# A change to a kernel

A Trainium2 kernel in Tile. Each change is traced through the code before it is run; then its result is given, and at the end why.

## The inputs

From the reference program:

~~~python
kernel_name = 'mk_adaln_ffn_d2_seqx_r4_e2e80c'
~~~

The reference program's inputs, by name, type and shape:

~~~text
x: float32 [32, 64, 1024]
cond_512: float32 [32, 128]
L0_cond_weights: float32 [4, 64, 64, 3]
L0_cond_biases: float32 [4, 64]
L0_cond_mod_w: float32 [4, 64, 128]
L0_cond_mod_b: float32 [4, 64]
L0_ffn_A: float32 [64, 16, 1024]
L0_ffn_B: float32 [64, 1024, 16]
L0_ffn_Wr: float32 [64, 1024]
L1_cond_weights: float32 [4, 64, 64, 3]
L1_cond_biases: float32 [4, 64]
L1_cond_mod_w: float32 [4, 64, 128]
L1_cond_mod_b: float32 [4, 64]
L1_ffn_qweight: int32 [128, 1024]
L1_ffn_scales: float32 [1024, 1]
L1_ffn_zeros: float32 [1024, 1]
L1_ffn_bias: float32 [1024]
~~~

## The kernel

This version passes the check below. Parts that the changes do not touch are left out, as marked.

~~~python
from contextlib import ExitStack, nullcontext
import concourse.bass as bass
import concourse.tile as tile
from concourse import mybir
from concourse.masks import make_identity
from concourse._compat import with_exitstack
F32 = mybir.dt.float32
I32 = mybir.dt.int32
F32R = mybir.dt.float32r
AF = mybir.ActivationFunctionType
ALU = mybir.AluOpType
AX = mybir.AxisListType
P = 128
C = 64
NL = 4
KT = 3
B = 32
NP = B // 2
L = 1024
HL = L // 2
HQ = HL // 2 + 1
NC = L // P
H = 512
E = 64
R = 16
TOPK = 16
PACK = 8
QW = L + 2
QC = QW // 3
SCALING = 2.0
EPS = 1e-8 * C * KT
LOW = -3.0e38
NT = 7
NB = 9
CHUNKS = ((0, 18), (18, 41), (41, 64))
AW = E + E * R
BITS = 12
RADIX = float(1 << BITS)
YD, YO, YE = HQ, 3 * HQ, 4 * HQ + 1
XD, XE, Y, FW = L + 4, 3 * HQ - 1, YE + 4 * P, 8 * P
O_XE = 2 * XD
O_Y = O_XE + 2 * XE
O_FW = O_Y + 2 * Y
CV = O_FW + 2 * FW
@with_exitstack
def adaln_ffn_kernel(ctx: ExitStack, tc: tile.TileContext, t, out: bass.AP):
    nc = tc.nc
    PS = bass.MemoryType.PSUM
    const = ctx.enter_context(tc.tile_pool(name="const", bufs=1))
    dram = ctx.enter_context(tc.tile_pool(name="dram", bufs=1, space=bass.MemoryType.DRAM))
    wk = ctx.enter_context(tc.tile_pool(name="wk", bufs=2))
    wts = ctx.enter_context(tc.tile_pool(name="wts", bufs=1))
    tok = ctx.enter_context(tc.tile_pool(name="tok", bufs=2))
    tiny = ctx.enter_context(tc.tile_pool(name="tiny", bufs=1))
    cps = ctx.enter_context(tc.tile_pool(name="cps", bufs=3, space=PS))
    mps = ctx.enter_context(tc.tile_pool(name="mps", bufs=1, space=PS))
    fps = ctx.enter_context(tc.tile_pool(name="fps", bufs=4, space=PS))
    halves = [slice(0, C), slice(C, P)]
    def cpst(name):
        return cps.tile([P, H], F32, tag="cps", name=name)
    def mpst(name):
        return mps.tile([P, H], F32, tag="mps", name=name)
    def fpst(name):
        return fps.tile([P, H], F32, tag="fps", name=name)
    ident = const.tile([P, P], F32, name="ident")
    make_identity(nc, ident)
    cv = const.tile([P, CV], F32, name="cv")
    cw = const.tile([P, NL, KT, P], F32, name="cw")
    cu = const.tile([P, KT, P], F32, name="cu")
    tw = const.tile([P, 2, 2, C], F32, name="tw")
    iw = const.tile([P, 6, 2, C], F32, name="iw")
    w3p = const.tile([P, 2, C], F32, name="w3p")
    c0 = const.tile([P, 3, P], F32, name="c0")
    sty0 = const.tile([P, B], F32, name="sty0")
    al0 = const.tile([P, B], F32, name="al0")
    be0 = const.tile([P, B], F32, name="be0")
    al1 = const.tile([P, B], F32, name="al1")
    al2 = const.tile([P, B], F32, name="al2")
    alp = const.tile([P, NL, NP], F32, name="alp")
    bep = const.tile([P, NL, NP], F32, name="bep")
    styp = const.tile([P, NP], F32, name="styp")
    rows = const.tile([B, 2, C], F32, name="rows")
    re = const.tile([P, 2, 2, P], F32, name="re")
    xg = const.tile([P, NP, 2, 8], F32, name="xg")
    eps = const.tile([P, 1], F32, name="eps")
    condT = const.tile([P, B], F32, name="condT")
    x1d = dram.tile([NP, P, 4, L // 4], F32, name="x1d")
    x1e = dram.tile([NP, P, 2, XE], F32, name="x1e")
    hgd = dram.tile([NP, P, L], F32, name="hgd")
    rowd = dram.tile([2, B, 2, C], F32, name="rowd")
    red = dram.tile([2, NP, 2, 2, 2, C], F32, name="red")
    def xdv(n):
        return cv[:, (n % 2) * XD : (n % 2 + 1) * XD]
    def xev(n):
        o = O_XE + (n % 2) * XE
        return cv[:, o : o + XE]
    def yv(n):
        o = O_Y + (n % 2) * Y
        return cv[:, o : o + Y]
    def fwv(n):
        o = O_FW + (n % 2) * FW
        return cv[:, o : o + FW]
    def tokens(tag, name, dt=F32R):
        return tok.tile([P, NC, P], dt, tag=tag, name=name, bufs=1 if tag == "td" else 2)
    def block(k, shape, dt, name):
        return wts.tile(shape, dt, tag=f"w{k}", name=name)
    def high(src, name):
        v = wk.tile([P, H], I32, tag="hi", name=name, bufs=2)[:, : src.shape[1]]
        nc.vector.tensor_scalar(
            v, src.bitcast(I32), BITS, BITS, ALU.logical_shift_right, ALU.logical_shift_left
        )
        return v.bitcast(F32)
    done, tbl, outers = {}, {}, {}
    WHOLE = (0, 1)
    def zeros_once():
        nc.vector.memset(eps, EPS)
        nc.gpsimd.memset(cw.rearrange("p b c d -> p (b c d)"), 0.0)
        nc.gpsimd.memset(cu.rearrange("p c d -> p (c d)"), 0.0)
        for v in (tw, iw):
            nc.gpsimd.memset(v.rearrange("p a b c -> p (a b c)"), 0.0)
        nc.gpsimd.memset(w3p[C:, 1], 0.0)
        nc.gpsimd.memset(re.rearrange("p a b c -> p (a b c)"), 0.0)
        nc.gpsimd.memset(c0.rearrange("p c d -> p (c d)"), 0.0)
    def factors(i, *rooms):
        used = [0 for _ in rooms]
        def tmp(*shape):
            n = 1
            for s in shape:
                n *= s
            k = next(k for k, v in enumerate(rooms) if used[k] + n <= v.shape[1])
            v = rooms[k][:, used[k] : used[k] + n]
            used[k] += n
            if len(shape) == 2:
                v = v.rearrange("p (a b) -> p a b", a=shape[0])
            if len(shape) == 3:
                v = v.rearrange("p (a b c) -> p a b c", a=shape[0], b=shape[1])
            return v
# ... lines 138 to 188 left out
                done["blur"] = nc.gpsimd.tensor_copy(
                    iw[hs, o : o + len(k), o], t0[hs, 1 + k[0] : 2 + k[-1] : 2]
                )
# ... lines 192 to 207 left out
        ps = cpst(f"w2t{i}")
# ... lines 209 to 218 left out
        def bib(l):
            return bi[:, l : l + 1].to_broadcast([P, B])
# ... lines 221 to 232 left out
        for h, hs in enumerate(halves):
# ... lines 234 to 239 left out
            )
        yield
        tm, cst = tmp(B), tmp(B)
        for l, src in ((2, be[:, 1]), (3, tm)):
            ps = mpst(f"cs{i}_{l}")[:, :B]
            for k in range(KT):
                nc.tensor.matmul(ps, cw[:, l, k], src, start=(k == 0), stop=(k == KT - 1))
            dst = tm if l == 2 else cst
            nc.vector.scalar_tensor_tensor(dst, ps, 8.0, al[:, l], ALU.mult, ALU.mult)
            nc.vector.tensor_tensor(dst, dst, be[:, l], ALU.add)
            if l == 2:
                yield
        last_rows(i, 1, cst)
        nc.sync.dma_start(rowd[i], rows)
        yield
    def last_rows(i, k, v):
        ps = mpst(f"rows{i}_{k}")
        nc.tensor.transpose(ps[:B, :C], v[:C], ident[:C, :C])
        nc.scalar.copy(rows[:, k], ps[:B, :C])
        if i == 0:
            ps = fpst(f"rows{i}_{k}b")[:, : 4 * C].rearrange("p (n c) -> p n c", n=4)
            for n in range(4):
                nc.tensor.matmul(
                    ps[:, n],
                    ident[:B, n : n + 1].to_broadcast([B, P]),
                    rows[:, k],
                    start=True,
                    stop=True,
                )
            for p in WHOLE:
                if k == 0:
                    tbl[i, p] = wk.tile([P, 2, 2, C], F32, tag="tbl", name=f"tbl{i}_{p}", bufs=3)
                nc.scalar.copy(tbl[i, p][:, :, k], ps[:, 2 * p : 2 * p + 2])
    def split_weights(raw, w, ks, into, name):
        for k in ks:
            ws = block(k, [P, 3, w], F32R, f"{name}{k}")
            for c in range(0, w, H):
                cs = slice(c, min(c + H, w))
                h = high(raw[k][:, cs], f"{name}h{k}_{c}")
                nc.gpsimd.tensor_tensor(ws[:, 1, cs], raw[k][:, cs], h, ALU.subtract)
                nc.scalar.copy(ws[:, 0, cs], h)
            nc.vector.scalar_tensor_tensor(
                ws[:, 2], ws[:, 1], -RADIX, ws[:, 0], ALU.mult, ALU.add
            )
            into.append(ws)
    def load_a():
        raw = []
        wr = t["wrT"].rearrange("(s q) e -> s q e", q=NC)
        av = t["aT"].rearrange("(s q) f -> s q f", q=NC)
        for n, (a, b) in enumerate(((0, 3), (3, 6), (6, 8))):
            r = block(5 + n, [P, 3, AW], F32, f"araw{n}")
            nc.gpsimd.dma_start(r[:, : b - a, :E], wr[:, a:b])
            nc.gpsimd.dma_start(r[:, : b - a, E:], av[:, a:b])
            raw += [r[:, j] for j in range(b - a)]
        return raw
    def load_b(ks, into):
        for k in ks:
            r = cv[:, k * L : (k + 1) * L]
            nc.sync.dma_start(r, t["bm"][k * P : (k + 1) * P])
            into.append(r)
    def load_q():
        qw = wk.tile([P, L], I32, tag="w4", name="qw", bufs=3)
        nc.sync.dma_start(qw, t["qweight"])
        return qw
    def unpacked(qw):
        wq = []
        for j in range(PACK):
            if j % 3 == 0:
                w = block(j // 3, [P, 3, QW], F32R, f"wq{j}")
            v = w[:, j % 3]
            nc.gpsimd.memset(v[:, 0:1].bitcast(F32), 1.0)
            nc.gpsimd.memset(v[:, 1:2].bitcast(F32), 0.0)
            for c in range(2):
                nib = wk.tile([P, H], I32, tag="hi", name=f"nib{j}_{c}", bufs=2)
# ... lines 314 to 327 left out
    def ends(i, lo, hi, room, behind=()):
# ... lines 329 to 332 left out
        def tmp(w):
            v = room[:, used[0] : used[0] + n * w].rearrange("p (n w) -> p n w", w=w)
            used[0] += n * w
            return v
        def scaled(dst, ps, l):
            a = alp[:, l, lo:hi].unsqueeze(2).to_broadcast([P, n, dst.shape[2]])
            b = bep[:, l, lo:hi].unsqueeze(2).to_broadcast([P, n, dst.shape[2]])
            nc.vector.tensor_tensor(dst, ps, a, ALU.mult)
            eng.tensor_tensor(dst, dst, b, ALU.add)
        def sides(v):
            return v.rearrange("p n (s w) -> p n s w", s=2)
        xe = tmp(14)
# ... lines 345 to 347 left out
        behind = iter(behind)
        def next_behind():
            v = next(behind, None)
            return tc.issue_after(v.ins) if v else nullcontext()
# ... lines 352 to 357 left out
        ps = mpst(f"ye{g}")[:, : n * 10].rearrange("p (n w) -> p n w", w=10)
# ... lines 359 to 367 left out
        ps = mpst(f"ue{g}")[:, : n * 18].rearrange("p (n w) -> p n w", w=18)
# ... lines 369 to 380 left out
        yield
        def blur(dst, v, count):
            m = sides(tmp(2 * count))
            eng.tensor_tensor(dst, v[..., 0:count], v[..., 3 : 3 + count], ALU.add)
            eng.tensor_tensor(m, v[..., 1 : 1 + count], v[..., 2 : 2 + count], ALU.add)
            nc.vector.scalar_tensor_tensor(dst, m, 3.0, dst, ALU.mult, ALU.add)
        ze = tmp(16)
        nc.gpsimd.memset(ze[:, :, 0:1], 0.0)
        nc.gpsimd.memset(ze[:, :, 15:16], 0.0)
        blur(sides(ze[:, :, 1:15]), sides(ue), 7)
        ve = tmp(16)
        nc.gpsimd.memset(ve[:, :, 0:2], 0.0)
        nc.gpsimd.memset(ve[:, :, 14:16], 0.0)
        ps = mpst(f"ve{g}")[:, : n * 12].rearrange("p (n w) -> p n w", w=12)
        for k in range(KT):
            nc.tensor.matmul(
                sides(ps), cw[:, 2, k], sides(ze)[..., k : k + 6], start=(k == 0), stop=(k == KT - 1)
            )
        with next_behind():
            scaled(ve[:, :, 2:14], ps, 2)
        bt = sides(tmp(10))
        blur(bt, sides(ve), 5)
        if i == 1:
            yield
        ps = mpst(f"re{g}")[:, : n * 4].rearrange("p (n w) -> p n w", w=4)
        for k in range(KT):
            nc.tensor.matmul(
                sides(ps), cw[:, 3, k], bt[..., k : k + 3 : 2], start=(k == 0), stop=(k == KT - 1)
            )
        rp = tmp(4)
        with next_behind():
            scaled(rp, ps, 3)
        if i == 1:
            yield
        ps = mpst(f"rt{g}")
        nc.tensor.transpose(ps[: 4 * n, :P], rp.rearrange("p n w -> p (n w)"), ident)
        rt = room[: 4 * n, used[0] : used[0] + P]
        done["re"] = nc.scalar.copy(rt, ps[: 4 * n, :P])
        if lo == 0 and i == 0:
            outers[0] = rt
        for w in range(2):
            nc.sync.dma_start(
                red[i, lo:hi, :, :, 1 - w].rearrange("n s h c -> (n s) h c"),
                rt[w : 4 * n : 2].rearrange("q (h c) -> q h c", h=2),
            )
    def tables(i, p):
        v = tbl[i, p] = wk.tile([P, 2, 2, C], F32, tag="tbl", name=f"tbl{i}_{p}", bufs=3)
        nc.sync.dma_start(
            v.rearrange("p a b c -> p (a b c)"),
            rowd[i, 2 * p : 2 * p + 2].rearrange("a b c -> (a b c)").partition_broadcast(P),
        )
    def outer_outputs(i, p):
        v = re[:, p % 2].rearrange("p h c -> p (h c)")
        for s, row in enumerate((slice(0, 1), slice(P - 1, P))):
            nc.sync.dma_start(v[row], red[i, p, s : s + 1].rearrange("s h v c -> s (h v c)"))
    def composed1(i, p):
        r = wk.tile([P, 2, 2, C], F32, tag="r3", name=f"r3_{i}_{p}", bufs=1)
        for h in range(2):
            n = 2 * p + h
            nc.vector.scalar_tensor_tensor(
                r[:, :, h],
                w3p,
                al2[:, n : n + 1],
                tbl[i, p][:, h, 0].unsqueeze(1).to_broadcast([P, 2, C]),
                ALU.mult,
                ALU.mult,
            )
        ps = (fpst if i == 1 and p > 2 else mpst)(f"g{i}_{p}")
        for k in range(2):
            nc.tensor.matmul(
                ps[:, k * P : (k + 2) * P],
                tw[:, k].rearrange("p a b -> p (a b)"),
                r.rearrange("p a b c -> p (a b c)"),
                start=(k == 0),
                stop=(k == 1),
                skip_group_check=True,
            )
        g = wk.tile([P, 3, 2, C], F32, tag="g", name=f"gs{i}_{p}", bufs=1)
        v = ps[:, : 3 * P].rearrange("p (k h c) -> p k h c", k=3, h=2)
        for h in range(2):
            n = 2 * p + h
            nc.scalar.activation(g[:, :, h], v[:, :, h], AF.Copy, scale=al1[:, n : n + 1])
        return g
    def composed2(i, p, g):
        ps = mpst(f"f{i}_{p}")
# ... lines 466 to 468 left out
        for m, (e, n, k) in enumerate(steps):
            v = gv[:, 0::2] if k == 0 else gv[:, 1:2]
            done["f"] = nc.tensor.matmul(
                pv[:, n : n + 2 - k],
                iw[:, e].rearrange("p a b -> p (a b)"),
                v,
                start=(m == 0),
                stop=(m == len(steps) - 1),
                skip_group_check=True,
            )
        pv = ps.rearrange("p (n h c) -> p n h c", n=4, h=2)
        fw = []
        for h in range(2):
            f = fwv(h)
            once = i == 0 and p == 0
            f8 = f[:, : 8 * C].rearrange("p (k c) -> p k c", c=C)
            nc.scalar.copy(f8[:, 0::2], pv[:, :, h])
            copy = nc.vector.tensor_copy if once else nc.scalar.copy
            copy(f8[:C, 1::2], pv[C:, :, h])
            copy(f8[C:, 1:7:2], pv[:C, 1:, h])
            v = f[:, : 4 * P].rearrange("p (a two b) -> p a two b", two=2, b=P)
            (nc.vector if once else nc.gpsimd).tensor_tensor(
                f[:, 4 * P : 6 * P].rearrange("p (a b) -> p a b", b=P),
                v[:, :, 0],
                v[:, :, 1],
                ALU.add,
            )
            done["sum"] = nc.gpsimd.tensor_tensor(
                f[:, 6 * P :], f[:, : 2 * P], f[:, 2 * P : 4 * P], ALU.add
            )
            fw.append(f)
        return fw
    def clear(i):
        for n in range(2):
            if i == 0:
                nc.gpsimd.memset(xdv(n)[:, 0 : L + 3 : L + 2], 0.0)
            nc.gpsimd.memset(fwv(n)[C:, NT * C : 8 * C], 0.0)
    def clear_y(ys):
        for y in ys:
            nc.gpsimd.memset(y[:, YO : YO + HQ + 1 : HQ], 0.0)
    def load_x(i, n):
        if i == 0:
            xd = xdv(n)
            src = t["x"][n // 2, halves[n % 2], :]
            nc.sync.dma_start(xd[:C, 2 : L + 2], src)
            done["x"] = nc.sync.dma_start(xd[C:, 1 : L + 1], src)
            return xd[:, 2 : L + 3 : 4], xd[:, 0 : L + 1 : 4], xd[:, 4 : L + 1 : 4]
        for f in range(2):
            nc.sync.dma_start(xev(n)[halves[f]], x1e[n // 2, halves[n % 2], f, :])
    def differences(n, mid, before, behind):
        xe = xev(n)
        s = sty0[:, n : n + 1]
        nc.scalar.activation(xe[:, :HQ], mid, AF.Copy, scale=s)
        nc.vector.scalar_tensor_tensor(
            xe[:, 2 * HQ - 1 :], before, s, xe[:, :HQ], ALU.mult, ALU.subtract
        )
        done["xe"] = nc.vector.scalar_tensor_tensor(
            xe[:, HQ : 2 * HQ - 1], behind, s, xe[:, : HQ - 1], ALU.mult, ALU.subtract
        )
    def modulated(n):
        nc.scalar.activation(
            xdv(n)[:, : 3 * P], c0.rearrange("p a b -> p (a b)"), AF.Copy, scale=sty0[:, n : n + 1]
        )
    def first(i, n, y):
        a = al0[:, n : n + 1]
        xe = xev(n)
        w = c0 if i == 0 else xdv(n)[:, : 3 * P].rearrange("p (a b) -> p a b", a=3)
        mid = cpst(f"c{i}_{n}_1")[:, :HQ]
        nc.tensor.matmul(mid, w[:, 1], xe[:, :HQ], start=True, stop=True)
        yt = wk.tile([P, HQ], F32, tag="yt", name=f"yt{i}_{n}", bufs=2)
        nc.scalar.activation(yt, mid, AF.Identity, bias=be0[:, n : n + 1], scale=a)
        yb, yo = y[:, :HQ], y[:, YO : YO + HQ + 1]
        for q, w_, d, o in ((0, HQ, yb, 2 * HQ - 1), (2, HQ - 1, yo[:, 1:HQ], HQ)):
            ps = cpst(f"c{i}_{n}_{q}")[:, :w_]
            done["c"] = nc.tensor.matmul(ps, w[:, q], xe[:, o : o + w_], start=True, stop=True)
            nc.vector.scalar_tensor_tensor(d, ps, a, yt[:, :w_], ALU.mult, ALU.add)
        nc.vector.memset(yb[:C, 0:1], 0.0)
        nc.vector.memset(yb[C:, HQ - 1 : HQ], 0.0)
        d = y[:, YD:YO].rearrange("p (a b) -> p a b", a=2)
        for k in range(2):
            nc.vector.tensor_tensor(d[:, k], yo[:, k : k + HQ], yb, ALU.subtract)
        e = y[:, YE:].rearrange("p (a two b) -> p a two b", a=2, two=2)
        for k in range(2):
            nc.gpsimd.tensor_tensor(
                e[:, :, k], d[:, :, 2 * k : 2 * k + HQ - 2 : 2], d[:, :, 1 : HQ - 1 : 2], ALU.subtract
            )
        return y
    def rest(i, n, y, f):
        p, h = n // 2, n % 2
        whole = i == 0 and p in WHOLE
        key = f"x{i}_{p}"
        if h == 0:
            th = tokens("th", f"th{key}", F32 if whole else F32R)
            toks[key] = [th] if whole else [th, tokens("tl", f"tl{key}")]
        hs = halves[h]
        th = toks[key][0][:, :, hs]
        both = wk.tile([P, 4 * HQ], F32, tag="rt", name=f"rt{i}_{n}", bufs=1)
        def w(k):
            return f[:, k * P : (k + 1) * P]
        d = y[:, YD:YO].rearrange("p (a b) -> p a b", a=2)
        ps = cpst(f"r{i}_{n}_0")
        for j in range(2):
            for k in range(2):
                nc.tensor.matmul(
                    ps[:, j * P : (j + 1) * P],
                    y[:, j + k : j + k + 2 * P - 1 : 2],
# ... lines 575 to 578 left out
        for j in range(2):
            nc.tensor.matmul(
                ps[:, (2 + j) * P : (3 + j) * P],
                d[:, j, 1 : HQ - 1 : 2],
                w(6 + j),
                start=True,
                stop=True,
            )
        m = both[:, H : H + 2 * P]
        done["m"] = nc.vector.tensor_tensor(
            m.rearrange("p (q c) -> p q c", c=C),
            ps[:, 2 * P :].rearrange("p (q c) -> p q c", c=C),
            tbl[i, p][:, h, 1].unsqueeze(1).to_broadcast([P, 4, C]),
            ALU.add,
        )
        nc.vector.tensor_tensor(
            both[:, :H].rearrange("p (i q b) -> p i q b", q=2, i=2),
            ps[:, : 2 * P].rearrange("p (i b) -> p i b", i=2).unsqueeze(2).to_broadcast([P, 2, 2, P]),
            m.rearrange("p (q b) -> p q b", q=2).unsqueeze(1).to_broadcast([P, 2, 2, P]),
            ALU.add,
        )
        ps = (fpst if i == 1 and p > 0 else cpst)(f"r{i}_{n}_1")
        for j in range(4):
            q, k = j % 2, j // 2
            done["r"] = nc.tensor.matmul(
                ps[:, j * P : (j + 1) * P],
                y[:, YE + (2 * q + k) * P : YE + (2 * q + k + 1) * P],
                w(q + 2 * k),
                start=True,
                stop=True,
            )
        def shape(v):
            return v.rearrange("p (k c) -> p k c", c=C)
        if whole:
            done["r0"] = nc.vector.tensor_tensor(th, shape(ps), shape(both[:, :H]), ALU.add)
            return
        nc.vector.tensor_tensor(ps, ps, both[:, :H], ALU.add)
        nc.vector.copy_predicated(
            ps.rearrange("p (j c) -> p j c", j=4)[:, 0::3],
            ident[:, 0 : P : P - 1].bitcast(I32).unsqueeze(2).to_broadcast([P, 2, P]),
            re[:, p % 2, h].unsqueeze(1).to_broadcast([P, 2, P]),
        )
        split(ps, shape, th, toks[key][1][:, :, hs], f"h{i}_{p}_{h}")
        if i == 0 and h == 1:
            scaled_low(toks[key][1])
    def outer(p):
        th = toks[f"x0_{p}"][0]
        for s, row in enumerate((0, P - 1)):
            for v in range(2):
                if p in outers:
                    src = outers[p][4 * p + 2 * s + 1 - v :][:1]
                    src = src.rearrange("a (h c) -> a h c", h=2)
                else:
                    src = red[0, p, s : s + 1, :, v]
                nc.sync.dma_start(
                    th[row : row + 1, (NC - 2) * s + v].rearrange("a (h c) -> a h c", h=2), src
                )
    def split(ps, shape, hi, lo, name):
        h = shape(high(ps, name))
        nc.vector.tensor_tensor(lo, shape(ps), h, ALU.subtract)
        nc.scalar.copy(hi, h)
    def scaled_low(v):
        v = v.rearrange("p a b -> p (a b)")
        nc.scalar.activation(v, v, AF.Copy, scale=RADIX)
    toks = {}
    def crossed(key):
        if key in toks and len(toks[key]) == 2:
            td = tokens("td", f"td{key}")
            done["td"] = nc.gpsimd.tensor_tensor(
                *(v.rearrange("p a b -> p (a b)") for v in (td, *toks[key])), ALU.subtract
            )
            toks[key].append(td)
    def at(k):
        return k ^ 1
    def product(chunk, key, ws, order, limbs, ks=range(NC), first=0, last=NC - 1):
        banks, cols = chunk
        n = len(toks[key])
        for l in limbs:
            if l < n:
                for k in ks:
                    w = ws[k]
                    if n > 1:
                        w = w[:, l]
                    nc.tensor.matmul(
                        banks[l == 2],
                        toks[key][l][:, order(k)],
                        w[:, cols],
                        start=(k == first and l != 1),
                        stop=(k == last and l in (2, min(n, 2) - 1)),
                    )
    Q, D = (0, 1), (2,)
    def layer0(p, ws):
        hs = wk.tile([P, AW], F32, tag="w4", name=f"hs{p}", bufs=3)
        key = f"x0_{p}"
        whole = p in WHOLE
        def joined(col, w, qd):
            dst = hs[:, col : col + w]
            if whole:
                nc.scalar.copy(dst, qd[0])
                return
            nc.scalar.activation(dst, qd[0], AF.Copy, scale=1.0 + 1.0 / RADIX)
            nc.vector.scalar_tensor_tensor(dst, qd[1], -1.0 / RADIX, dst, ALU.mult, ALU.add)
        ga = tiny.tile([P, E], F32, tag="ga", name=f"ga_{p}")
        def gates():
            s0 = hs[:, :E]
            m0 = tiny.tile([P, 8], F32, tag="m0", name=f"m0_{p}")
            m1 = tiny.tile([P, 8], F32, tag="m1", name=f"m1_{p}")
            s1 = tiny.tile([P, E], F32, tag="s1", name=f"s1_{p}")
            s2 = tiny.tile([P, E], F32, tag="s2", name=f"s2_{p}")
# ... lines 688 to 691 left out
            nm = tiny.tile([P, 1], F32, tag="nm", name=f"nm_{p}")
            nc.vector.tensor_scalar_mul(nm, m0[:, 0:1], -1.0)
            ex = tiny.tile([P, E], F32, tag="ex", name=f"ex_{p}")
            nc.scalar.activation(ex, s0, AF.Exp, bias=nm)
            su = tiny.tile([P, 1], F32, tag="su", name=f"su_{p}")
# ... lines 697 to 700 left out
        def gated(c):
            a, b = CHUNKS[c]
            v = hs[:, E + a * R : E + b * R].rearrange("p (e r) -> p e r", r=R)
            g = ga[:, a:b].unsqueeze(2).to_broadcast([P, b - a, R])
            nc.gpsimd.tensor_tensor(v, v, g, ALU.mult)
        def chunk(c):
            a, b = CHUNKS[c]
            w = (b - a) * R + (E if c == 0 else 0)
            col = a * R + (E if c > 0 else 0)
            banks = [fpst(f"h{p}_{c}_{j}")[:, :w] for j in range(1 if whole else 2)]
            return banks, slice(col, col + w)
        def done_with(c, ch):
            product(ch, key, ws, at, D)
            joined(ch[1].start, ch[1].stop - ch[1].start, ch[0])
        if whole:
            three = [chunk(c) for c in range(3)]
            ks = (2, 3, 4, 5, 0, 1, 6, 7) if p == 0 else tuple(range(NC))
            for n, k in enumerate(ks):
                for ch in three:
                    product(ch, key, ws, at, Q, (k,), ks[0], ks[-1])
                if n in (1, 2, 4, 5, 6):
                    yield
            for c, ch in enumerate(three):
                done_with(c, ch)
                if c == 0:
                    gates()
            yield
            for c in range(3):
                gated(c)
            nc.sync.dma_start(hgd[p], hs[:, E:])
            return
        two = []
        for c in range(2):
            two.append(chunk(c))
            product(two[c], key, ws, at, Q)
            yield
        for c in range(2):
            done_with(c, two[c])
# ... lines 739 to 749 left out
    def load_h(p):
        hg = wk.tile([P, L], F32, tag="w4", name=f"hg{p}", bufs=3)
        nc.sync.dma_start(hg, hgd[p])
        return hg
    def turned_h(p, hg):
        whole = p in WHOLE
        key = f"h{p}"
        th = tokens("th", f"th{key}", F32 if whole else F32R)
# ... lines 758 to 766 left out
            def d(v):
                return v[:, ks].rearrange("p a b -> p (a b)")
# ... lines 769 to 775 left out
    def load_residual(p):
        if p in WHOLE:
            v = tokens("tl", f"xres{p}", F32).rearrange("p a b -> p (a b)")
        elif p < NP - 1:
            v = cv[:, O_Y + Y : O_Y + Y + L]
        elif p < NP:
            v = wk.tile([P, L], F32, tag="w4", name="xres", bufs=3)
        else:
            return
        nc.sync.dma_start(v, t["x"][p])
        residual[p] = v
    def layer0b(p, ws):
        whole = p in WHOLE
        key = f"h{p}"
        xres = residual.pop(p)
        x1 = wk.tile([P, L], F32, tag="w4", name=f"x1_{p}", bufs=3)
        x4 = x1.rearrange("p (f j) -> p j f", f=4)
        def banks(c):
            return [fpst(f"o{p}_{c}_{j}") for j in range(1 if whole else 2)]
        def joined(c, qd):
            cs = slice(c * H, (c + 1) * H)
            v = xres[:, cs]
            if not whole:
                nc.vector.scalar_tensor_tensor(v, qd[1], -SCALING / RADIX, v, ALU.mult, ALU.add)
            nc.vector.scalar_tensor_tensor(
                x4[:, c * P : (c + 1) * P],
                qd[0].rearrange("p (j f) -> p j f", f=4),
                SCALING if whole else SCALING * (1.0 + 1.0 / RADIX),
                v.rearrange("p (j f) -> p j f", f=4),
                ALU.mult,
                ALU.add,
            )
# ... lines 808 to 829 left out
        dd = wk.tile([P, 4 * HQ], F32, tag="rt", name=f"dd{p}", bufs=1)
# ... lines 831 to 842 left out
    def load_x1(p):
        if p < NP:
            v = wk.tile([P, L], F32, tag="w4", name=f"xb_{p}", bufs=3)
            nc.sync.dma_start(v, x1d[p].rearrange("p f j -> p (f j)"))
            residual[NP + p] = v
    def with_bias(p, aux):
        if p < NP:
            o = residual[p] = wk.tile([P, L], F32, tag="w4", name=f"o1_{p}", bufs=3)
            nc.gpsimd.tensor_tensor(
                o.rearrange("p (j f) -> p j f", f=4),
                residual.pop(NP + p).rearrange("p (f j) -> p j f", f=4),
                aux[:, 2].rearrange("p (j f) -> p j f", f=4),
                ALU.add,
            )
    def layer1(p, wq, aux):
        o = residual.pop(p)
        for c in range(3):
# ... lines 860 to 862 left out
            for j, half in enumerate(toks[f"x1_{p}"]):
# ... lines 864 to 871 left out
                if j == 0:
                    yield
            if c == 2:
                with_bias(p + 1, aux)
            a = 2 if c == 0 else 0
            cs = slice(c * QC + a - 2, (c + 1) * QC - 2)
            if c == 0:
                nrs = tiny.tile([P, 1], F32, tag="nrs", name=f"nrs{p}")
                nc.vector.tensor_scalar_mul(nrs, ps[:, 0:1], -1.0)
                nc.vector.scalar_tensor_tensor(o, aux[:, 1], nrs, o, ALU.mult, ALU.add)
            s = wk.tile([P, QC], F32, tag="yt", name=f"sc{p}_{c}", bufs=2)[:, : QC - a]
            nc.vector.tensor_tensor(s, ps[:, a:], aux[:, 0, cs], ALU.mult)
            nc.gpsimd.tensor_tensor(o[:, cs], o[:, cs], s, ALU.add)
            yield
        nc.sync.dma_start(out[p], o)
    todo = [(i, p) for i in range(2) for p in range(NP)]
    LAST = NP - 4
    xin, ys, gs, fw = {}, {}, {}, {}
    def load(k, h=None):
        if k < len(todo):
            i, p = todo[k]
            for h in range(2) if h is None else (h,):
                xin.setdefault(k, []).append(load_x(i, 2 * p + h))
    def tables_of(k):
        if k < len(todo):
            tables(*todo[k])
    def outer_of(k):
        if k < len(todo):
            outer_outputs(*todo[k])
    def begin(k):
        if k < len(todo):
            i, p = todo[k]
            for h in range(2):
                if i == 0:
                    differences(2 * p + h, *xin[k][h])
                else:
                    modulated(2 * p + h)
    def compose(k):
        if k < len(todo):
            gs[k] = composed1(*todo[k])
    def conv(k, h, y=None):
        if k < len(todo):
            i, n = todo[k][0], 2 * todo[k][1] + h
            y = yv(n) if y is None else y
            ys.setdefault(k, []).append(first(i, n, y))
            if i == 1:
                load(k + 1, h)
    def weights(k):
        if k < len(todo):
            fw[k] = composed2(*todo[k], gs.pop(k))
    def later(k, h):
        if k < len(todo):
            i, p = todo[k]
            rest(i, 2 * p + h, ys[k][h], fw[k][h])
    def run(g):
        for _ in g:
            pass
    nc.sync.dma_start(condT, t["condT"])
    zeros_once()
    set0 = factors(0, *(block(k, [P, 3 * AW], F32, f"room{k}") for k in range(2)))
    next(set0)
    clear(0)
    room4 = block(4, [P, 3 * AW], F32, "room4")
    y1 = [room4[:, h * Y : (h + 1) * Y] for h in range(2)]
    clear_y([yv(0), yv(1)] + y1)
    load(0)
    with tc.issue_after(done["x"].ins):
        for s, c in enumerate((0, L - 8)):
            nc.sync.dma_start(xg[:, :, s], t["x"][:, :, c : c + 8].rearrange("n p w -> p n w"))
    for _ in range(2):
        next(set0)
    with tc.issue_after(done["blur"].ins):
        begin(0)
        compose(0)
        for h in range(2):
            conv(0, h)
    anchors = [done["xe"]]
    load(1)
    weights(0)
    with tc.issue_after(done["f"].ins):
        next(set0)
    with tc.issue_after(done["sum"].ins):
        araw = load_a()
    with tc.issue_after(done["f"].ins):
        begin(1)
        compose(1)
        for h in range(2):
            conv(1, h, y1[h])
    with tc.issue_after(done["c"].ins):
        run(set0)
    set_ends = ends(0, 0, NP, block(2, [P, 3 * AW], F32, "room2"), anchors)
    for h in range(2):
        next(set_ends)
        later(0, h)
        anchors.append(done["r0"])
    run(set_ends)
    outer(0)
    load(2)
    tables_of(2)
    behind = [done[v].ins for v in ("re", "r0")]
    with ExitStack() as stack:
        for v in behind:
            stack.enter_context(tc.issue_after(v))
        weights(1)
    wa, wb, braw = [], [], []
    for k in range(NP):
        last = k == NP - 1
        ahead = k == len(WHOLE)
        if k + 2 < NP and not ahead:
            begin(k + 2)
        if k + 2 < NP:
            outer_of(k + 2)
        if ahead:
            load(k + 3)
            tables_of(k + 3)
            for h in range(2):
                later(k + 1, h)
                conv(k + 2, h)
            weights(k + 2)
        if last:
            hg = load_h(0)
        main = layer0(k, araw if k in WHOLE else wa)
        next(main)
        if k == 0:
            with ExitStack() as stack:
                for v in behind:
                    stack.enter_context(tc.issue_after(v))
                split_weights(araw, AW, range(5), wa, "wa")
        if k + 3 < NP and not ahead:
            load(k + 3)
            tables_of(k + 3)
        beside = [[] for _ in range(5)]
        if not ahead and not last:
            beside[1] += [(later, k + 1, 0)]
            beside[3] += [(later, k + 1, 1)]
            if k + 2 < NP:
                beside[2] += [(conv, k + 2, 0), (compose, k + 2)]
                beside[4] += [(conv, k + 2, 1)]
        if k == 1:
            kept = wk.tile([P, AW], F32, tag="w4", name="kept", bufs=3)
            nc.scalar.copy(kept, araw[7])
            araw[7] = kept
            beside[1] += [(split_weights, araw, AW, (5,), wa, "wa")]
            beside[3] += [(split_weights, araw, AW, (6,), wa, "wa")]
            beside[4] += [(weights, k + 2)]
        for fs in beside:
            for f, *v in fs:
                f(*v)
            next(main)
        if last:
            load_b(range(5, NC), braw)
            turned_h(0, hg)
        elif k + 1 in WHOLE:
            outer(k + 1)
        if k + 2 < NP and not ahead and k != 1:
            weights(k + 2)
        if k == 1:
            begin(k + 3)
# ... lines 1030 to 1144 left out
def kernel(**inputs):
# ... lines 1146 to 1150 left out
    for name, a in _laid_out({k: _np.asarray(v) for k, v in inputs.items()}).items():
        arrays[f"in_{name}_dram"] = a
        args[name] = nc.dram_tensor(
            f"in_{name}_dram", a.shape, mybir.dt.from_np(a.dtype), kind="ExternalInput"
        ).ap()
    out = nc.dram_tensor("out_dram", (NP, P, L), F32, kind="ExternalOutput").ap()
# ... lines 1157 to 1161 left out
~~~

## The check

Each version is built for the chip and then run in the instruction-level simulator with its race detector on. The run must end, and the outputs must be finite and agree with the reference within bounds. A version can fail by a data race, a semaphore race, a deadlock, NaN or inf, wrong values, a read of memory that it has not written, or a refusal by the build. The simulator fills memory that was never written with NaN and refuses most reads of bytes that still belong to an earlier tile. Tile gives a tile its slot at its first write; tiles of one tag take their slots in the order in which the code first writes them, while other ready work may be reordered; a deadlock over slots is found when the kernel is built.

## Change 1, to the kernel above

~~~diff
--- before.py
+++ after.py
@@ -112,6 +112,7 @@
         return v.bitcast(F32)
     done, tbl, outers = {}, {}, {}
     WHOLE = (0, 1)
+    DIRECT = 4
     def zeros_once():
         nc.vector.memset(eps, EPS)
         nc.gpsimd.memset(cw.rearrange("p b c d -> p (b c d)"), 0.0)
@@ -257,19 +258,21 @@
         nc.tensor.transpose(ps[:B, :C], v[:C], ident[:C, :C])
         nc.scalar.copy(rows[:, k], ps[:B, :C])
         if i == 0:
-            ps = fpst(f"rows{i}_{k}b")[:, : 4 * C].rearrange("p (n c) -> p n c", n=4)
-            for n in range(4):
-                nc.tensor.matmul(
-                    ps[:, n],
-                    ident[:B, n : n + 1].to_broadcast([B, P]),
-                    rows[:, k],
-                    start=True,
-                    stop=True,
-                )
-            for p in WHOLE:
-                if k == 0:
-                    tbl[i, p] = wk.tile([P, 2, 2, C], F32, tag="tbl", name=f"tbl{i}_{p}", bufs=3)
-                nc.scalar.copy(tbl[i, p][:, :, k], ps[:, 2 * p : 2 * p + 2])
+            spread_rows(0, k)
+    def spread_rows(p, k):
+        ps = fpst(f"rows{k}_{p}")[:, :P].rearrange("p (n c) -> p n c", n=2)
+        for h in range(2):
+            n = 2 * p + h
+            nc.tensor.matmul(
+                ps[:, h],
+                ident[:B, n : n + 1].to_broadcast([B, P]),
+                rows[:, k],
+                start=True,
+                stop=True,
+            )
+        if k == 0:
+            tbl[0, p] = wk.tile([P, 2, 2, C], F32, tag="tbl", name=f"tbl0_{p}", bufs=3)
+        nc.scalar.copy(tbl[0, p][:, :, k], ps)
     def split_weights(raw, w, ks, into, name):
         for k in ks:
             ws = block(k, [P, 3, w], F32R, f"{name}{k}")
@@ -281,16 +284,20 @@
             nc.vector.scalar_tensor_tensor(
                 ws[:, 2], ws[:, 1], -RADIX, ws[:, 0], ALU.mult, ALU.add
             )
-            into.append(ws)
+            into[k] = ws
     def load_a():
-        raw = []
         wr = t["wrT"].rearrange("(s q) e -> s q e", q=NC)
         av = t["aT"].rearrange("(s q) f -> s q f", q=NC)
-        for n, (a, b) in enumerate(((0, 3), (3, 6), (6, 8))):
+        raw = [None] * NC
+        for n, parts in enumerate((((2, 5),), ((5, 6), (0, 2)), ((6, 8),))):
             r = block(5 + n, [P, 3, AW], F32, f"araw{n}")
-            nc.gpsimd.dma_start(r[:, : b - a, :E], wr[:, a:b])
-            nc.gpsimd.dma_start(r[:, : b - a, E:], av[:, a:b])
-            raw += [r[:, j] for j in range(b - a)]
+            j = 0
+            for a, b in parts:
+                nc.sync.dma_start(r[:, j : j + b - a, E:], av[:, a:b])
+                nc.sync.dma_start(r[:, j : j + b - a, :E], wr[:, a:b])
+                for q in range(a, b):
+                    raw[q] = r[:, j + q - a]
+                j += b - a
         return raw
     def load_b(ks, into):
         for k in ks:
@@ -400,8 +407,7 @@
             scaled(ve[:, :, 2:14], ps, 2)
         bt = sides(tmp(10))
         blur(bt, sides(ve), 5)
-        if i == 1:
-            yield
+        yield
         ps = mpst(f"re{g}")[:, : n * 4].rearrange("p (n w) -> p n w", w=4)
         for k in range(KT):
             nc.tensor.matmul(
@@ -410,8 +416,7 @@
         rp = tmp(4)
         with next_behind():
             scaled(rp, ps, 3)
-        if i == 1:
-            yield
+        yield
         ps = mpst(f"rt{g}")
         nc.tensor.transpose(ps[: 4 * n, :P], rp.rearrange("p n w -> p (n w)"), ident)
         rt = room[: 4 * n, used[0] : used[0] + P]
@@ -486,8 +491,11 @@
             copy = nc.vector.tensor_copy if once else nc.scalar.copy
             copy(f8[:C, 1::2], pv[C:, :, h])
             copy(f8[C:, 1:7:2], pv[:C, 1:, h])
+            fw.append(f)
+            if i == 0 and p in WHOLE:
+                continue
             v = f[:, : 4 * P].rearrange("p (a two b) -> p a two b", two=2, b=P)
-            (nc.vector if once else nc.gpsimd).tensor_tensor(
+            nc.gpsimd.tensor_tensor(
                 f[:, 4 * P : 6 * P].rearrange("p (a b) -> p a b", b=P),
                 v[:, :, 0],
                 v[:, :, 1],
@@ -496,7 +504,6 @@
             done["sum"] = nc.gpsimd.tensor_tensor(
                 f[:, 6 * P :], f[:, : 2 * P], f[:, 2 * P : 4 * P], ALU.add
             )
-            fw.append(f)
         return fw
     def clear(i):
         for n in range(2):
@@ -506,9 +513,9 @@
     def clear_y(ys):
         for y in ys:
             nc.gpsimd.memset(y[:, YO : YO + HQ + 1 : HQ], 0.0)
-    def load_x(i, n):
+    def load_x(i, n, room=None):
         if i == 0:
-            xd = xdv(n)
+            xd = xdv(n) if room is None else room
             src = t["x"][n // 2, halves[n % 2], :]
             nc.sync.dma_start(xd[:C, 2 : L + 2], src)
             done["x"] = nc.sync.dma_start(xd[C:, 1 : L + 1], src)
@@ -529,21 +536,8 @@
         nc.scalar.activation(
             xdv(n)[:, : 3 * P], c0.rearrange("p a b -> p (a b)"), AF.Copy, scale=sty0[:, n : n + 1]
         )
-    def first(i, n, y):
-        a = al0[:, n : n + 1]
-        xe = xev(n)
-        w = c0 if i == 0 else xdv(n)[:, : 3 * P].rearrange("p (a b) -> p a b", a=3)
-        mid = cpst(f"c{i}_{n}_1")[:, :HQ]
-        nc.tensor.matmul(mid, w[:, 1], xe[:, :HQ], start=True, stop=True)
-        yt = wk.tile([P, HQ], F32, tag="yt", name=f"yt{i}_{n}", bufs=2)
-        nc.scalar.activation(yt, mid, AF.Identity, bias=be0[:, n : n + 1], scale=a)
+    def differences_of(y):
         yb, yo = y[:, :HQ], y[:, YO : YO + HQ + 1]
-        for q, w_, d, o in ((0, HQ, yb, 2 * HQ - 1), (2, HQ - 1, yo[:, 1:HQ], HQ)):
-            ps = cpst(f"c{i}_{n}_{q}")[:, :w_]
-            done["c"] = nc.tensor.matmul(ps, w[:, q], xe[:, o : o + w_], start=True, stop=True)
-            nc.vector.scalar_tensor_tensor(d, ps, a, yt[:, :w_], ALU.mult, ALU.add)
-        nc.vector.memset(yb[:C, 0:1], 0.0)
-        nc.vector.memset(yb[C:, HQ - 1 : HQ], 0.0)
         d = y[:, YD:YO].rearrange("p (a b) -> p a b", a=2)
         for k in range(2):
             nc.vector.tensor_tensor(d[:, k], yo[:, k : k + HQ], yb, ALU.subtract)
@@ -552,6 +546,41 @@
             nc.gpsimd.tensor_tensor(
                 e[:, :, k], d[:, :, 2 * k : 2 * k + HQ - 2 : 2], d[:, :, 1 : HQ - 1 : 2], ALU.subtract
             )
+    def first(i, n, y, x):
+        a = al0[:, n : n + 1]
+        p = n // 2
+        if i == 0 and p in WHOLE:
+            yb, yo = (y[:, o : o + w] for o, w in zip(((0, YO), (YD, YE))[p], (HQ, HQ + 1)))
+        else:
+            yb, yo = y[:, :HQ], y[:, YO : YO + HQ + 1]
+        if i == 0 and p < DIRECT:
+            w = wk.tile([P, 2, P], F32, tag="cm", name=f"cm{n}", bufs=2)
+            nc.scalar.activation(w, c0[:, 0::2], AF.Copy, scale=sty0[:, n : n + 1])
+            mid, before, behind = x
+            for q, d, v in ((0, yb, before), (2, yo[:, 1:HQ], behind)):
+                ps = cpst(f"c{i}_{n}_{q}")[:, : d.shape[1]]
+                nc.tensor.matmul(ps, w[:, 1 - q // 2], mid[:, : d.shape[1]], start=True, stop=False)
+                done["c"] = nc.tensor.matmul(ps, w[:, q // 2], v, start=False, stop=True)
+                nc.scalar.activation(d, ps, AF.Identity, bias=be0[:, n : n + 1], scale=a)
+            nc.vector.memset(yb[:C, 0:1], 0.0)
+            nc.vector.memset(yb[C:, HQ - 1 : HQ], 0.0)
+            if p in WHOLE:
+                return yb, yo
+            differences_of(y)
+            return y
+        xe = xev(n)
+        w = c0 if i == 0 else xdv(n)[:, : 3 * P].rearrange("p (a b) -> p a b", a=3)
+        mid = cpst(f"c{i}_{n}_1")[:, :HQ]
+        nc.tensor.matmul(mid, w[:, 1], xe[:, :HQ], start=True, stop=True)
+        yt = wk.tile([P, HQ], F32, tag="yt", name=f"yt{i}_{n}", bufs=2)
+        nc.scalar.activation(yt, mid, AF.Identity, bias=be0[:, n : n + 1], scale=a)
+        for q, w_, d, o in ((0, HQ, yb, 2 * HQ - 1), (2, HQ - 1, yo[:, 1:HQ], HQ)):
+            ps = cpst(f"c{i}_{n}_{q}")[:, :w_]
+            done["c"] = nc.tensor.matmul(ps, w[:, q], xe[:, o : o + w_], start=True, stop=True)
+            nc.vector.scalar_tensor_tensor(d, ps, a, yt[:, :w_], ALU.mult, ALU.add)
+        nc.vector.memset(yb[:C, 0:1], 0.0)
+        nc.vector.memset(yb[C:, HQ - 1 : HQ], 0.0)
+        differences_of(y)
         return y
     def rest(i, n, y, f):
         p, h = n // 2, n % 2
@@ -562,9 +591,28 @@
             toks[key] = [th] if whole else [th, tokens("tl", f"tl{key}")]
         hs = halves[h]
         th = toks[key][0][:, :, hs]
-        both = wk.tile([P, 4 * HQ], F32, tag="rt", name=f"rt{i}_{n}", bufs=1)
         def w(k):
             return f[:, k * P : (k + 1) * P]
+        def shape(v):
+            return v.rearrange("p (k c) -> p k c", c=C)
+        if whole:
+            yb, yo = y
+            ps = cpst(f"r{i}_{n}")
+            for j in range(4):
+                for k in range(4):
+                    v = (yo, yb)[(j + k) % 2]
+                    o = j // 2 + k // 2 + (j % 2) * (k % 2)
+                    done["r"] = nc.tensor.matmul(
+                        ps[:, j * P : (j + 1) * P],
+                        v[:, o : o + 2 * P - 1 : 2],
+                        w(k),
+                        start=(k == 0),
+                        stop=(k == 3),
+                    )
+            c = tbl[i, p][:, h, 1].unsqueeze(1).to_broadcast([P, 2 * 4, C])
+            done["r0"] = nc.vector.tensor_tensor(th, shape(ps), c, ALU.add)
+            return
+        both = wk.tile([P, 4 * HQ], F32, tag="rt", name=f"rt{i}_{n}", bufs=1)
         d = y[:, YD:YO].rearrange("p (a b) -> p a b", a=2)
         ps = cpst(f"r{i}_{n}_0")
         for j in range(2):
@@ -607,11 +655,6 @@
                 start=True,
                 stop=True,
             )
-        def shape(v):
-            return v.rearrange("p (k c) -> p k c", c=C)
-        if whole:
-            done["r0"] = nc.vector.tensor_tensor(th, shape(ps), shape(both[:, :H]), ALU.add)
-            return
         nc.vector.tensor_tensor(ps, ps, both[:, :H], ALU.add)
         nc.vector.copy_predicated(
             ps.rearrange("p (j c) -> p j c", j=4)[:, 0::3],
@@ -714,11 +757,11 @@
             joined(ch[1].start, ch[1].stop - ch[1].start, ch[0])
         if whole:
             three = [chunk(c) for c in range(3)]
-            ks = (2, 3, 4, 5, 0, 1, 6, 7) if p == 0 else tuple(range(NC))
+            ks = (2, 3, 4, 5, 0, 1, 6, 7)
             for n, k in enumerate(ks):
                 for ch in three:
                     product(ch, key, ws, at, Q, (k,), ks[0], ks[-1])
-                if n in (1, 2, 4, 5, 6):
+                if n in (0, 1, 2, 3, 5):
                     yield
             for c, ch in enumerate(three):
                 done_with(c, ch)
@@ -887,11 +930,11 @@
     todo = [(i, p) for i in range(2) for p in range(NP)]
     LAST = NP - 4
     xin, ys, gs, fw = {}, {}, {}, {}
-    def load(k, h=None):
+    def load(k, h=None, rooms=(None, None)):
         if k < len(todo):
             i, p = todo[k]
             for h in range(2) if h is None else (h,):
-                xin.setdefault(k, []).append(load_x(i, 2 * p + h))
+                xin.setdefault(k, []).append(load_x(i, 2 * p + h, rooms[h]))
     def tables_of(k):
         if k < len(todo):
             tables(*todo[k])
@@ -899,7 +942,7 @@
         if k < len(todo):
             outer_outputs(*todo[k])
     def begin(k):
-        if k < len(todo):
+        if DIRECT <= k < len(todo):
             i, p = todo[k]
             for h in range(2):
                 if i == 0:
@@ -909,11 +952,10 @@
     def compose(k):
         if k < len(todo):
             gs[k] = composed1(*todo[k])
-    def conv(k, h, y=None):
+    def conv(k, h):
         if k < len(todo):
             i, n = todo[k][0], 2 * todo[k][1] + h
-            y = yv(n) if y is None else y
-            ys.setdefault(k, []).append(first(i, n, y))
+            ys.setdefault(k, []).append(first(i, n, yv(n), xin[k][h]))
             if i == 1:
                 load(k + 1, h)
     def weights(k):
@@ -932,48 +974,38 @@
     next(set0)
     clear(0)
     room4 = block(4, [P, 3 * AW], F32, "room4")
-    y1 = [room4[:, h * Y : (h + 1) * Y] for h in range(2)]
-    clear_y([yv(0), yv(1)] + y1)
+    x1 = [room4[:, h * XD : (h + 1) * XD] for h in range(2)]
+    for v in x1:
+        nc.gpsimd.memset(v[:, 0 : L + 3 : L + 2], 0.0)
+    clear_y([yv(0), yv(1)])
+    for h in range(2):
+        nc.gpsimd.memset(yv(h)[:, YE : YE + HQ + 1 : HQ], 0.0)
     load(0)
-    with tc.issue_after(done["x"].ins):
-        for s, c in enumerate((0, L - 8)):
-            nc.sync.dma_start(xg[:, :, s], t["x"][:, :, c : c + 8].rearrange("n p w -> p n w"))
+    load(1, rooms=x1)
+    araw = load_a()
+    for s, c in enumerate((0, L - 8)):
+        nc.sync.dma_start(xg[:, :, s], t["x"][:, :, c : c + 8].rearrange("n p w -> p n w"))
     for _ in range(2):
         next(set0)
-    with tc.issue_after(done["blur"].ins):
-        begin(0)
-        compose(0)
-        for h in range(2):
-            conv(0, h)
-    anchors = [done["xe"]]
-    load(1)
+    compose(0)
+    for h in range(2):
+        conv(0, h)
     weights(0)
-    with tc.issue_after(done["f"].ins):
-        next(set0)
-    with tc.issue_after(done["sum"].ins):
-        araw = load_a()
-    with tc.issue_after(done["f"].ins):
-        begin(1)
-        compose(1)
-        for h in range(2):
-            conv(1, h, y1[h])
-    with tc.issue_after(done["c"].ins):
-        run(set0)
-    set_ends = ends(0, 0, NP, block(2, [P, 3 * AW], F32, "room2"), anchors)
+    run(set0)
+    spread_rows(1, 0)
     for h in range(2):
-        next(set_ends)
+        conv(1, h)
+    compose(1)
+    for h in range(2):
         later(0, h)
-        anchors.append(done["r0"])
-    run(set_ends)
-    outer(0)
+    spread_rows(1, 1)
+    weights(1)
     load(2)
     tables_of(2)
-    behind = [done[v].ins for v in ("re", "r0")]
-    with ExitStack() as stack:
-        for v in behind:
-            stack.enter_context(tc.issue_after(v))
-        weights(1)
-    wa, wb, braw = [], [], []
+    set_ends = ends(0, 0, NP, block(2, [P, 3 * AW], F32, "room2"))
+    next(set_ends)
+    next(set_ends)
+    wa, wb, braw = {}, {}, []
     for k in range(NP):
         last = k == NP - 1
         ahead = k == len(WHOLE)
@@ -993,14 +1025,15 @@
         main = layer0(k, araw if k in WHOLE else wa)
         next(main)
         if k == 0:
-            with ExitStack() as stack:
-                for v in behind:
-                    stack.enter_context(tc.issue_after(v))
-                split_weights(araw, AW, range(5), wa, "wa")
+            split_weights(araw, AW, (3, 0, 1, 2, 4), wa, "wa")
         if k + 3 < NP and not ahead:
             load(k + 3)
             tables_of(k + 3)
         beside = [[] for _ in range(5)]
+        if k == 0:
+            beside[0] += [(next, set_ends)]
+            beside[2] += [(next, set_ends)]
+            beside[3] += [(run, set_ends), (outer, 0)]
         if not ahead and not last:
             beside[1] += [(later, k + 1, 0)]
             beside[3] += [(later, k + 1, 1)]
~~~

### Trace

1. Hunks in order.
 - `DIRECT = 4` is added.
 - `spread_rows(p, k)` replaces the shared broadcast with one `fps` bank per pair. It writes `tbl[0, p]`, tag `tbl`.
 - `split_weights` stores `into[k]`. `load_a` reorders the slices in tags w5, w6, w7 and issues from sync.
 - `ends`: two `if i == 1: yield` become plain `yield`.
 - `composed2` skips the sums for pairs 0 and 1. `load_x` takes a room.
 - `first` gains a direct path (tag `cm`, two accumulating matmuls). `rest` gains a 16-matmul path for whole pairs.
 - `layer0` uses one k order and yields at n in (0, 1, 2, 3, 5).
 - The preamble is reordered and the `issue_after` blocks go. `ends` is advanced twice before the loop; the rest moves into `beside` of k = 0, with `outer(0)`.

2. Input rooms. XD = 1028, so two rooms take 2056 of the 3264 columns of room4. The edge columns 0 and 1026 get the memset `v[:, 0 : L + 3 : L + 2]`. The DMAs fill 2..1025 in the lower half and 1..1024 in the upper half. Does a strided read touch a column nobody wrote? `mid` reads 2, 6, ..., 1026; `before` reads 0..1024; `behind` reads 4..1024. Lower-half column 1 and upper-half column 1025 are in none of these. Closed by the slices returned in `load_x`.

3. `first`, direct path. `mid` has 257 columns, `before` 257, `behind` 256. `d` is 257 wide for q = 0 and 256 for q = 2. The two matmuls into one `cps` bank are start then stop over the same region, and 257 fp32 fit in 512. The weights `w[:, 1]` and `w[:, 0]` come from c0 planes 2 and 0. The difference form gives W1·m + W2·(b − m) or W0·(b − m) with a composed middle plane. The lines that build c0 are left out, so the identity of the planes cannot be checked here.

4. y layout. Pair 0 uses columns 0..256 and 771..1028. Pair 1 uses 257..513 and 1029..1286. These are disjoint. The edge zeros come from `clear_y` at 771 and 1028 and from the new memset at 1029 and 1286. Pair 2 overwrites in `conv(2, h)`, which is traced after `later(1, h)`: beside[1] before beside[2], and beside[3] before beside[4]. Closed.

5. `rest`, whole path. The largest offset is j = 3, k = 3: o = 1 + 1 + 1 = 3, and the last index is 3 + 254 = 257, inside `yo`'s 258. For j = 3, k = 2, `yb` has o = 2 and last index 256, inside 257. Each j is one complete group of four matmuls on its own 128 columns, one group after another. A later `start` clears bits only, and the earlier groups are already finished. Closed.

6. Tables. `spread_rows(0, k)` runs inside `last_rows`. `spread_rows(1, 0)` comes before `compose(1)`, and `spread_rows(1, 1)` before `later(1, ...)`. `tables_of(2)` is the third of three `tbl` slots. Closed.

7. Weights. Slices 2, 3, 4 sit in w5; 5, 0, 1 in w6; 6, 7 in w7. At k = 1 the split of 5 is traced after n = 1, so wa5 waits for the n = 2 product (k = 4) to release w5. Does that form a cycle? That product needs only `th`, `araw` and banks already held, so it can be scheduled ahead. wa6 likewise waits for n = 4 and 5. At k = 0, wa2 waits for room2, whose later users are the rest of `ends` and `outer(0)`. Nothing printed makes them need wa2. No cycle shows.

8. Order of `outer(0)`. It writes token slices 0, 1, 6, 7. The products with k = 2, 3, 4, 5 read slices 3, 2, 5, 4 through `k ^ 1`. The first `next(main)` runs n = 0; beside[0], [1] and [2] are followed by n = 1, 2, 3. Then beside[3] runs `(run, set_ends), (outer, 0)` before n = 4 reads slice 1. There are six yields in all (five plus the last) and six `next` calls. Closed for pair 0.

9. Who else reads what `ends` writes? It writes `red[i, lo:hi, ...]` at its very end, after the transpose into `rt`. The old preamble called `run(set_ends)` before the loop, so `red[0]` was complete for all 16 pairs. The new preamble calls `next(set_ends)` twice. The old code also made two successful `next` calls for i = 0, so at least two yields stood there already. The two newly unconditional ones follow them, the last after `scaled(rp, ps, 3)`. The two preamble calls therefore stop before the `re` matmuls, and `red` is not written yet. At k = 0, beside[0] and beside[2] advance it to the two new yields at most, and only `run` in beside[3] reaches the `red` DMAs.

10. The loop head between the last two hunks is unchanged: `if k + 2 < NP: outer_of(k + 2)`. At k = 0 this calls `outer_outputs(0, 2)`, before `main` is even created. That issues `nc.sync.dma_start(v[row], red[i, p, s : s + 1]...)` for s = 0 and 1, with i = 0 and p = 2. The source is `red[0, 2, 0]` and `red[0, 2, 1]`. Is there an earlier writer? `red` is written only in `ends`, and the i = 0 pass covers pairs 0..15 in one piece in beside[3]. No printed line writes it sooner.

11. Could dependency tracking put the write first? Dependencies follow code order, so a read traced before a write makes the write wait for the read. The read takes bytes nobody has written, on every schedule. At k = 1 `outer_of(3)` comes after the write and is sound, but pair 2 is never loaded again. `re[:, 0]` rows 0 and 127 then reach `copy_predicated` in `later(2, h)`, so NaN would spread into the tokens if the read itself went unnoticed.

12. Remaining places. `outer(1)` reads `red[0, 1]` after the beside loop of k = 0, so it is in order. `begin(4)` at k = 1 still calls `differences`. The `cm` tag adds 2 × 1024 bytes per partition, and the total cannot be formed from the printed lines.

13. Weighing. The certain fault is the `outer_of(2)` DMA from `red[0, 2]` at k = 0, ahead of the only writes of that DRAM tile. It is met before any consumer of `re` for pair 2, so the unwritten read comes before any NaN in the results. The slot waits of step 7 are possible risks only. The forecast is a failure by reading memory that was never written.

Verdict before the run: it reads memory that it has not written, or goes out of bounds (chance of passing: 4 in 100).

### Result

The version produced NaN or inf.

~~~text
NonfiniteError: red_110 has 256 nan elements, 100%
~~~

## Trying a fix

Steps 9 to 11 found this fault. The message's 256 elements, all NaN, are one transfer `red[0, 2, s : s + 1]`: 2 × 2 × C = 256 values, read by `outer_of(2)` at k = 0 before `run(set_ends)` writes `red`. The read has to follow that run and precede `later(2, 0)`.

~~~diff
--- before.py
+++ after.py
@@ -1012,5 +1012,5 @@
         if k + 2 < NP and not ahead:
             begin(k + 2)
-        if k + 2 < NP:
+        if 0 < k < NP - 2:
             outer_of(k + 2)
         if ahead:
@@ -1034,5 +1034,5 @@
             beside[0] += [(next, set_ends)]
             beside[2] += [(next, set_ends)]
-            beside[3] += [(run, set_ends), (outer, 0)]
+            beside[3] += [(run, set_ends), (outer, 0), (outer_of, 2)]
         if not ahead and not last:
             beside[1] += [(later, k + 1, 0)]
~~~

`outer_of(2)` now follows the `red` writes in code order, so its two loads wait for them, and `re[:, 0]` is still filled before `later(2, 0)` at k = 1. Pairs 3 and up keep their place. No tile or byte is added, and the new loads sit behind nothing that needs them. The risk left is numerical or a race: the run stopped early, and the planes of `c0` and parts of `ends` are unseen. A pass is likely. Chance of passing: 85 in 100.

The patched version gave wrong values.

~~~text
output 0 (32, 64, 1024): relative error 2.902e-01 (under 2e-2 is asked for); farthest at (6, 4, 237): -57.302555084228516 for 141.0869140625
~~~

### A second try, on top of the first

The first fault is gone: the run now ends with finite numbers, and a second fault shows that it hid. Output 0 is off by 2.902e-01, farthest in batch 6, the first half of pair 3. `xdv(n)` has two rooms, so every pair loaded there overwrites the one before. `begin(k + 2)` used to consume a pair at the loop head, before `load(k + 3)`. The change makes `begin` skip pairs below `DIRECT = 4`, and `first` reads `xin` itself, in beside[2] and beside[4], after that load. So `conv(2, h)` reads pair 3 and `conv(3, h)` reads pair 4. A repair has to load each half only after the convolution that reads its room, yet before `begin(4)` at the end of k = 1. The preamble's `load(2)` already follows `conv(0, h)`.

~~~diff
--- before.py
+++ after.py
@@ -1028,5 +1028,6 @@
             split_weights(araw, AW, (3, 0, 1, 2, 4), wa, "wa")
         if k + 3 < NP and not ahead:
-            load(k + 3)
+            if k + 2 >= DIRECT:
+                load(k + 3)
             tables_of(k + 3)
         beside = [[] for _ in range(5)]
@@ -1041,4 +1042,7 @@
                 beside[2] += [(conv, k + 2, 0), (compose, k + 2)]
                 beside[4] += [(conv, k + 2, 1)]
+                if k + 2 < DIRECT:
+                    beside[2] += [(load, k + 3, 0)]
+                    beside[4] += [(load, k + 3, 1)]
         if k == 1:
             kept = wk.tile([P, AW], F32, tag="w4", name="kept", bufs=3)
~~~

At k = 0 and 1 each half of the next pair now follows the matmuls that read its room, and both halves of pair 4 are in place before `begin(4)`. Halves are appended in the order 0, 1, so `xin` keeps its indexing. From k = 2 the loads stand as before. No space is added. Two wrong pairs of sixteen fit an error of 0.29. A further numerical fault hidden by this one is possible but not indicated. Chance of passing: 90 in 100.

The patched version passed the check.

The pass confirms both repairs together: the first run tested the `outer_of` move, the second the deferred loads. It was not run on a chip. The patch cures both faults and keeps the direct path and the split `ends`. It gives up the early outer-row load for pair 2, and the x loads for pairs 3 and 4 now wait for the convolutions that read their rooms, where in the kernel before the change they waited only for `differences`. The second try said that a repair has to load each half after the convolution; that is one way, and a separate room for the next pair, if there is space, would keep the data as well. The printed lines show no other place to mend.

## Why change 1 failed

Tile tracks dependencies in traced order, so a read traced first is never made to wait for the later write. Before the change, `run(set_ends)` in the preamble put every write of `red` for i = 0 ahead of the loop.

The second rule is the same one for a reused room: a refill waits for the reads traced before it, while a read traced after it is ordered behind the refill and takes the new data. That raises no race and leaves no NaN, only wrong values. What protected the rooms was `differences`, which copied what was needed into `xev(n)` before the refill.

A chip would be harmed too (not run): the DMA would fetch stale DRAM into the `re` rows that `copy_predicated` puts into pair 2's tokens.

The trace in hindsight. The forecast named the right first fault, and steps 9 and 10 decided it. The check reported it as NaN or inf and not, as step 13 had it, as a read of unwritten memory.

A second fault was missed. Step 12 looked at `begin(4)` but not at the pairs that `begin` now skips, and no step compared `load(k + 3)` with the new, later reader in `conv(k + 2, h)`. The first try's run showed it as wrong values.

The failing run does not settle the step 3 doubt about c0, but the patched version keeps those lines and passes, which clears it. The slot doubt of step 7 and the space doubt of step 12 are cleared by the failing run itself, since it was built and reached the simulator. Steps 3 and 9 leaned on left-out lines; step 9 inferred its yields from the old calls.

To carry over. When code that writes a tile is moved later in traced order, list every reader of that tile by trace order, including unchanged lines such as those at a loop head. When a stage that consumed a shared buffer is skipped, recheck each refill against the new, later reader.
